# A change to a kernel

A Trainium2 kernel in Tile. Each change is traced through the code before it is run; then its result is given, and at the end why.

## The inputs

The reference program's inputs, by name, type and shape:

~~~text
L0_attn_x: float32 [4, 2048, 256]
L0_attn_w_qkv: float32 [768, 256]
L0_attn_w_out: float32 [256, 256]
L0_ffn_w_router: float32 [8, 256]
L0_ffn_w_gate: float32 [512, 256]
L0_ffn_w_down: float32 [8, 256, 512]
L0_c: float32 [4, 256]
L0_wmod: float32 [256, 1536]
~~~

## The kernel

This version passes the check below.

~~~python
import math
from contextlib import ExitStack
import concourse.bass as bass
import concourse.tile as tile
from concourse import mybir
from concourse.masks import make_identity, make_upper_triangular
from concourse._compat import with_exitstack
F32 = mybir.dt.float32
AF = mybir.ActivationFunctionType
ALU = mybir.AluOpType
AX = mybir.AxisListType
P = 128
NB, L, D = 4, 2048, 256
DH = 16
NE = 8
HID = 512
N = NB * L
CAP = math.ceil(N / NE * 1.25)
G = 512
NT = G // P
GPB = L // G
NH = D // P
HPH = P // DH
NF = HID // P
LN_EPS = 1e-5
DEN_EPS = 1e-6
GATE_EPS = 1e-6
I32 = mybir.dt.int32
SLOTS = NE * CAP
O_SMALL = D + NH * 32
O_CW, O_TOK, O_GB, W = HID, HID + NE, HID + NE + 4, HID + NE + 4 + D
FAR = 65536.0
HB = 3
TPE = CAP // P
BLOCKS = [(0, TPE % 4)] * (TPE % 4 > 0) + [(i, 4) for i in range(TPE % 4, TPE, 4)]
@with_exitstack
def adaln_block(ctx: ExitStack, tc, x, wqkvT, woutT, wrT, wgT, wdT, cT, wmod, out):
    nc = tc.nc
    PSUM = bass.MemoryType.PSUM
    const = ctx.enter_context(tc.tile_pool(name="const", bufs=1))
    ps = ctx.enter_context(tc.tile_pool(name="ps", bufs=3, space=PSUM))
    tokens = ctx.enter_context(ExitStack())
    xpool = tokens.enter_context(tc.tile_pool(name="xpool", bufs=5))
    def bank(name):
        return ps.tile([P, 512], F32, tag="bank", name=name)
    xg = x.rearrange("(g j p) d -> g p j d", p=P, j=NT)
    og = out.rearrange("(g j p) d -> g p j d", p=P, j=NT)
    xs = {}
    def load_x(g):
        xs[g] = xpool.tile([P, NT, D], F32, tag="x", name=f"x_{g}")
        nc.sync.dma_start(xs[g], xg[g])
    ident = const.tile([P, P], F32, name="ident")
    tri = const.tile([P, P], F32, name="tri")
    bd = const.tile([P, 2, DH], F32, name="bd")
    mod32 = const.tile([P, 32], F32, name="mod32")
    ones = const.tile([P, P], F32, name="ones")
    ones_g = const.tile([P, G], F32, name="ones_g")
    hsel = const.tile([P, HPH], F32, name="hsel")
    par = const.tile([P, 2], F32, name="par")
    tri8 = const.tile([P, NE, NE], F32, name="tri8")
    hpick = const.tile([P, NH, 32], F32, name="hpick")
    spread = const.tile([P, NH * HPH, DH], F32, name="spread")
    mhalf = const.tile([P, 2 * NT], F32, name="mhalf")
    vpads = [const.tile([P, NT, D // 32, 3, DH], F32, name=f"vpad{i}") for i in range(2)]
    slots = tc.dram_tile([SLOTS, W], F32, name="slots")
    mod_d = tc.dram_tile([NB, 2, D], F32, name="mod_d")
    free = const.tile([P, O_GB], F32, name="free")
    tok0 = const.tile([P, NT], F32, name="tok0")
    cnt0 = const.tile([P, NE], F32, name="cnt0")
    last_slot = const.tile([P, NE], F32, name="last_slot")
    choice = const.tile([P, 2], F32, name="choice")
    wqkv_sb = const.tile([P, NH, 3 * D], F32, name="wqkv_sb")
    wout_sb = const.tile([P, NH, D], F32, name="wout_sb")
    wr_sb = const.tile([P, NH, NE], F32, name="wr_sb")
    wg_sb = const.tile([P, NH, HID], F32, name="wg_sb")
    wr32 = const.tile([P, NH, 32], F32, name="wr32")
    modc = const.tile([P, 4, NH, NB], F32, name="modc")
    modr = const.tile([P, NB, 2, D], F32, name="modr")
    ps_sc = tokens.enter_context(tc.tile_pool(name="ps_sc", bufs=1, space=PSUM))
    ps_o = tokens.enter_context(tc.tile_pool(name="ps_o", bufs=1, space=PSUM))
    w1 = tokens.enter_context(tc.tile_pool(name="w1", bufs=1))
    w2 = tokens.enter_context(tc.tile_pool(name="w2", bufs=2))
    w4 = tokens.enter_context(tc.tile_pool(name="w4", bufs=4))
    small = tokens.enter_context(tc.tile_pool(name="small", bufs=2))
    setup = ExitStack()
    sp = setup.enter_context(tc.tile_pool(name="setup", bufs=1))
    hrows = []
    def constants_first():
        nc.gpsimd.memset(mhalf, -0.5)
        make_identity(nc, ident)
        nc.gpsimd.memset(free, 0.0)
        nc.gpsimd.memset(free[:, O_TOK : O_TOK + 1], FAR)
    def constants_heads():
        nc.gpsimd.memset(ones_g, 1.0)
        nc.gpsimd.memset(hsel, 1.0)
        nc.gpsimd.affine_select(
            out=hsel, in_=hsel, compare_op=ALU.is_ge, fill=0.0, base=0,
            pattern=[[-DH, HPH]], channel_multiplier=1,
        )
        nc.gpsimd.affine_select(
            out=hsel, in_=hsel, compare_op=ALU.is_ge, fill=0.0, base=DH - 1,
            pattern=[[DH, HPH]], channel_multiplier=-1,
        )
        for q in range(2):
            nc.vector.tensor_reduce(par[:, q : q + 1], hsel[:, q::2], AX.X, ALU.add)
        nc.gpsimd.memset(hpick, 0.0)
        for h in range(NH):
            nc.gpsimd.tensor_copy(hpick[:, h, h * HPH : (h + 1) * HPH], hsel)
    def constants_spread():
        nc.vector.tensor_reduce(mod32, ident.rearrange("p (j e) -> p e j", e=32), AX.X, ALU.add)
        nc.gpsimd.tensor_copy(spread, mod32[:, : NH * HPH].unsqueeze(2).to_broadcast([P, NH * HPH, DH]))
    def constants_last():
        make_upper_triangular(nc, tri, 1.0, diag=True)
        nc.gpsimd.tensor_copy(bd, par.unsqueeze(2).to_broadcast([P, 2, DH]))
        nc.gpsimd.memset(ones, 1.0)
        nc.gpsimd.memset(wr32, 0.0)
        nc.gpsimd.tensor_copy(wr32[:, :, :NE], wr_sb)
        nc.gpsimd.memset(tri8, 1.0)
        nc.gpsimd.affine_select(
            out=tri8, in_=tri8, compare_op=ALU.is_gt, fill=0.0, base=0,
            pattern=[[1, NE], [-1, NE]], channel_multiplier=0,
        )
        nc.gpsimd.iota(
            tok0, pattern=[[P, NT]], base=0, channel_multiplier=1, allow_small_or_imprecise_dtypes=True
        )
        nc.gpsimd.iota(
            last_slot, pattern=[[CAP, NE]], base=CAP - 1, channel_multiplier=0, allow_small_or_imprecise_dtypes=True
        )
        nc.gpsimd.iota(
            choice, pattern=[[1, 2]], base=0, channel_multiplier=0, allow_small_or_imprecise_dtypes=True
        )
        nc.gpsimd.memset(cnt0, 0.0)
        nc.gpsimd.tensor_scalar(cnt0[:1, :], last_slot[:1, :], float(-CAP), None, ALU.add)
    c_sb = sp.tile([P, NH, NB], F32, name="c_sb")
    wmod_sb = sp.tile([P, NH, 6 * D], F32, name="wmod_sb")
    sc = sp.tile([P, NH, NB], F32, name="sc")
    def load_all():
        wm = wmod.rearrange("(k p) m -> p k m", p=P)
        nc.scalar.dma_start(c_sb, cT.rearrange("(k p) b -> p k b", p=P))
        load_x(0)
        nc.scalar.dma_start(wmod_sb[:, :, : 2 * D], wm[:, :, : 2 * D])
        nc.sync.dma_start(wqkv_sb, wqkvT.rearrange("(k p) m -> p k m", p=P))
        nc.scalar.dma_start(wmod_sb[:, :, 2 * D :], wm[:, :, 2 * D :])
        load_x(1)
        nc.scalar.dma_start(wout_sb, woutT.rearrange("(k p) m -> p k m", p=P))
        nc.scalar.dma_start(wr_sb, wrT.rearrange("(k p) m -> p k m", p=P))
        nc.sync.dma_start(wg_sb, wgT.rearrange("(k p) m -> p k m", p=P))
        load_x(2)
    def silu_c():
        th = sp.tile([P, NH, NB], F32, name="th_c")
        nc.scalar.activation(th, c_sb, AF.Tanh, scale=0.5)
        nc.vector.scalar_tensor_tensor(sc, th, 1.0, c_sb, ALU.add, ALU.mult)
        nc.vector.tensor_scalar(sc, sc, 0.5, None, ALU.mult)
    def modulation_columns(which, at):
        pc = bank(f"pc_{at}")
        for i, m in enumerate(which):
            for h in range(NH):
                o = (i * NH + h) * NB
                for k in range(NH):
                    nc.tensor.matmul(
                        pc[:, o : o + NB],
                        wmod_sb[:, k, m * D + h * P : m * D + (h + 1) * P],
                        sc[:, k, :],
                        start=(k == 0),
                        stop=(k == NH - 1),
                    )
        n = NH * NB
        for i in range(2):
            nc.vector.tensor_scalar(
                modc[:, at + i].rearrange("p h b -> p (h b)"), pc[:, i * n : (i + 1) * n], float(i), None, ALU.add
            )
    mod_rows = sp.tile([NB, 2, D], F32, name="mod_rows")
    def row_products(i, pair):
        pg = bank(f"pg_{i}")
        for n, m in enumerate(pair):
            for k in range(NH):
                nc.tensor.matmul(
                    pg[:NB, n * D : (n + 1) * D], sc[:, k, :], wmod_sb[:, k, m * D : (m + 1) * D],
                    start=(k == 0), stop=(k == NH - 1),
                )
        return pg
    def gate_rows(pg):
        sgn = sp.tile([NB, 2 * D], F32, name="sgn")
        neg = sp.tile([NB, 2 * D], F32, name="neg")
        nc.vector.tensor_scalar(sgn, pg[:NB, :], 0.0, 2.0, ALU.is_ge, ALU.mult)
        nc.vector.tensor_scalar(neg, pg[:NB, :], -1.0, 0.25, ALU.mult, ALU.max)
        nc.vector.tensor_tensor(neg, neg, pg[:NB, :], ALU.max)
        nc.vector.scalar_tensor_tensor(
            mod_rows.rearrange("b a d -> b (a d)"), sgn, -1.0, neg, ALU.add, ALU.mult
        )
        nc.sync.dma_start(mod_d, mod_rows)
        for i in range(2):
            for b in range(NB):
                nc.sync.dma_start(modr[:, b, i, :], mod_d[b : b + 1, i, :].to_broadcast([P, D]))
    def token_rows():
        setup.close()
        hpool = tokens.enter_context(tc.tile_pool(name="hpool", bufs=1))
        for i in range(HB):
            hr = hpool.tile([P, NT, W], F32, name=f"hrow{i}")
            nc.gpsimd.memset(hr[:, :, O_TOK:O_GB], 0.0)
            hrows.append(hr)
    def after(later, earlier):
        for e in earlier:
            tc.add_manual_dep(
                later.ins, e.ins.name, mybir.DependencyInfo(mybir.DependencyClass.Sync, mybir.DependencyReason.DATA),
                reason="rows in DRAM",
            )
    def apart(inst, group, join=True):
        tc.declare_no_dep(inst.ins, group=group, query=mybir.DependencyQuery.ANY_SYNC, reason="different rows")
        if join:
            tc.add_to_no_dep_group(group, inst.ins)
    G_ = {}
    def sums(g):
        xn = G_["xna", g] = w1.tile([P, NT, D], F32, tag="xna", name=f"xna_{g}")
        sm = small.tile([P, NT], F32, tag="suma", name=f"suma_{g}")
        for j in range(NT):
            nc.scalar.activation(xn[:, j, :], xs[g][:, j, :], AF.Identity, accum_out=sm[:, j : j + 1])
        nm = G_["nm"] = small.tile([P, 2 * NT], F32, tag="nm", name=f"nm_{g}")
        nc.gpsimd.tensor_scalar(nm[:, NT:], sm, -1.0 / D, None, ALU.mult)
    def second_moments(g):
        nm = G_.setdefault("nm", None)
        if nm is None:
            nm = G_["nm"] = small.tile([P, 2 * NT], F32, tag="nm", name=f"nm2_{g}")
        mv = small.tile([P, NT, 2], F32, tag="mvm", name=f"mvm_{g}")
        for j in range(NT):
            nc.vector.bn_aggr(mv[:, j, :], G_["stm"][:, j, :])
        ve = G_["ve"] = small.tile([P, 2 * NT], F32, tag="ve", name=f"ve_{g}")
        nc.gpsimd.tensor_scalar(ve[:, :NT], mv[:, :, 1], LN_EPS, None, ALU.add)
        nc.gpsimd.tensor_scalar(nm[:, :NT], mv[:, :, 0], -1.0, None, ALU.mult)
    def squares(a):
        xn, nm = G_["xna", a], G_["nm"]
        sq = G_["sq", a] = small.tile([P, NT], F32, tag="sqa", name=f"sqa_{a}")
        for j in range(NT):
            nc.scalar.activation(
                xn[:, j, :], xs[a][:, j, :], AF.Square, bias=nm[:, NT + j : NT + j + 1],
                accum_out=sq[:, j : j + 1],
            )
    def deviations(m, a):
        if a is not None and ("sq", a) not in G_:
            squares(a)
        nm = G_.pop("nm")
        ve = G_.pop("ve", None)
        lo, hi = 0 if m is not None else NT, 2 * NT if a is not None else NT
        if ve is None:
            ve = small.tile([P, 2 * NT], F32, tag="ve", name=f"vea_{a}")
        if a is not None:
            nc.gpsimd.tensor_scalar(ve[:, NT:], G_.pop(("sq", a)), 1.0 / D, LN_EPS, ALU.mult, ALU.add)
        rstd = small.tile([P, 2 * NT], F32, tag="rstd", name=f"rstd_{m}_{a}")
        nc.gpsimd.tensor_tensor(rstd[:, lo:hi], ve[:, lo:hi], mhalf[:, lo:hi], ALU.pow)
        nmr = small.tile([P, 2 * NT], F32, tag="nmr", name=f"nmr_{m}_{a}")
        nc.gpsimd.tensor_tensor(nmr[:, lo:hi], nm[:, lo:hi], rstd[:, lo:hi], ALU.mult)
        G_["ns", "m"] = nmr[:, :NT], rstd[:, :NT]
        G_["ns", "a"] = nmr[:, NT:], rstd[:, NT:]
    def stats(g, j, src):
        if j == 0:
            G_["stm"] = small.tile([P, NT, 6], F32, tag="stm", name=f"stm_{g}")
        nc.vector.bn_stats(G_["stm"][:, j, :], src[:, j, :])
    def spread_of(part, which="m"):
        g, j0, n = part
        st = G_["stm"]
        mv = small.tile([P, NT, 2], F32, tag="mvm", name=f"mvm_{g}_{j0}")
        for j in range(n):
            nc.vector.bn_aggr(mv[:, j, :], st[:, j0 + j, :])
        ve = small.tile([P, NT], F32, tag="vem", name=f"vem_{g}_{j0}")
        nc.gpsimd.tensor_scalar(ve[:, :n], mv[:, :n, 1], LN_EPS, None, ALU.add)
        rstd = small.tile([P, NT], F32, tag="rstdm", name=f"rstdm_{g}_{j0}")
        nc.gpsimd.tensor_tensor(rstd[:, :n], ve[:, :n], mhalf[:, :n], ALU.pow)
        nm = small.tile([P, NT], F32, tag="nmm", name=f"nmm_{g}_{j0}")
        nc.gpsimd.tensor_scalar(nm[:, :n], mv[:, :n, 0], -1.0, None, ALU.mult)
        nmr = small.tile([P, NT], F32, tag="nmrm", name=f"nmrm_{g}_{j0}")
        nc.gpsimd.tensor_tensor(nmr[:, :n], nm[:, :n], rstd[:, :n], ALU.mult)
        G_["ns", which] = nmr, rstd
    def normalise(part, which, src, dst):
        g, j0, n = part
        nmr, rstd = G_.pop(("ns", which))
        for j in range(n):
            nc.scalar.activation(
                dst[:, j0 + j, :], src[:, j0 + j, :], AF.Identity, bias=nmr[:, j : j + 1], scale=rstd[:, j : j + 1]
            )
    def to_features(part, which, m):
        g, j0, n = part
        b = g // GPB
        xn = G_.pop(("xna", g)) if which == "a" else G_["xnm", g]
        hT = w1.tile([P, NH, G], F32, tag=f"hT{which}", name=f"hT{which}_{g}_{j0}", bufs=1 if which == "a" else 2)
        for h in range(NH):
            pt = bank(f"pt{which}_{g}_{h}_{j0}")
            for j in range(n):
                nc.tensor.transpose(pt[:, j * P : (j + 1) * P], xn[:, j0 + j, h * P : (h + 1) * P], ident)
            nc.scalar.activation(
                hT[:, h, : n * P], pt[:, : n * P], AF.Identity,
                bias=modc[:, m, h, b : b + 1], scale=modc[:, m + 1, h, b : b + 1],
            )
        G_[f"hT{which}", g if which == "a" else part] = hT
    def project(g, name, h, o, bufs, later=False):
        if h == 0:
            G_[name, g] = w2.tile([P, NH, G], F32, tag=name, name=f"{name}_{g}", bufs=bufs)
        hT, dst = G_["hTa", g], G_[name, g]
        pq = bank(f"p{name}_{g}_{h}")
        for k in range(NH):
            nc.tensor.matmul(
                pq, wqkv_sb[:, k, o + h * P : o + (h + 1) * P], hT[:, k, :], start=(k == 0), stop=(k == NH - 1)
            )
        ex = w2.tile([P, G], F32, tag="ex", name=f"ex{name}_{g}_{h}")
        nc.scalar.activation(ex, pq, AF.Exp)
        nc.scalar.activation(dst[:, h, :], pq, AF.Relu)
        if later:
            G_["ex", g, h] = ex
            return None
        return nc.vector.scalar_tensor_tensor(dst[:, h, :], ex, 1.0, dst[:, h, :], ALU.min, ALU.add)
    def finish_keys(g):
        for h in range(NH):
            kT, ex = G_["k", g], G_.pop(("ex", g, h))
            nc.vector.scalar_tensor_tensor(kT[:, h, :], ex, 1.0, kT[:, h, :], ALU.min, ALU.add)
    def values(g, j):
        hT, vp = G_["hTa", g], vpads[g % 2]
        pv = bank(f"pv_{g}_{j}")
        for i in range(2):
            for k in range(NH):
                nc.tensor.matmul(
                    pv[:, i * D : (i + 1) * D],
                    hT[:, k, (j + i) * P : (j + i + 1) * P],
                    wqkv_sb[:, k, 2 * D : 3 * D],
                    start=(k == 0),
                    stop=(k == NH - 1),
                )
        for i in range(2):
            nc.scalar.copy(
                vp[:, j + i, :, 0::2, :],
                pv[:, i * D : (i + 1) * D].rearrange("p (a q e) -> p a q e", q=2, e=DH),
            )
    def keys_by_token(g):
        kT = G_["k", g]
        kk = G_["kk", g] = w2.tile([P, NT, NH, P], F32, tag="kk", name=f"kk_{g}")
        for j in range(0, NT, 2):
            pk = bank(f"pk_{g}_{j}")
            for i in range(2):
                for h in range(NH):
                    nc.tensor.transpose(
                        pk[:, (i * NH + h) * P : (i * NH + h + 1) * P],
                        kT[:, h, (j + i) * P : (j + i + 1) * P],
                        ident,
                    )
            inst = nc.scalar.copy(kk[:, j : j + 2].rearrange("p j h s -> p (j h s)"), pk)
        return inst
    def running_keys(g, hs):
        kT = G_["k", g]
        if 0 in hs:
            G_["zc", g] = w2.tile([P, NH, G], F32, tag="zc", name=f"zc_{g}")
            G_["qs", g] = w2.tile([P, NH, G], F32, tag="qs", name=f"qs_{g}")
        zc = G_["zc", g]
        for h in hs:
            nc.vector.tensor_tensor_scan(
                zc[:, h, :], ones_g, kT[:, h, :],
                0.0 if g % GPB == 0 else G_["zc", g - 1][:, h, G - 1 : G],
                ALU.mult, ALU.add,
            )
            nc.gpsimd.tensor_tensor(G_["qs", g][:, h, :], zc[:, h, :], G_["q", g][:, h, :], ALU.mult)
    def denominators(g):
        zq = G_["qs", g]
        pd = bank(f"pd_{g}")[:, :P]
        for h in range(NH):
            for j in range(NT):
                nc.tensor.matmul(
                    pd[32 * j : 32 * j + 32, :], hpick[:, h, :], zq[:, h, j * P : (j + 1) * P],
                    start=(h == 0), stop=(h == NH - 1),
                )
        den = small.tile([P, P], F32, tag="den", name=f"den_{g}")
        nc.vector.tensor_scalar(den, pd, DEN_EPS, None, ALU.max)
        rden = small.tile([P, P], F32, tag="rden", name=f"rden_{g}")
        inst = nc.vector.reciprocal(rden, den)
        G_["rden", g] = rden
        return inst
    def scaled_q(g):
        rden, qT = G_.pop(("rden", g)), G_.pop(("q", g))
        qs = G_["qs", g]
        pr = ps_sc.tile([P, 4, NH, 2, P], F32, tag="psc", name=f"pr_{g}")
        for h in range(NH):
            for j in range(NT):
                nc.tensor.matmul(
                    pr[:, j, h, 0, :],
                    spread[32 * j : 32 * j + 32, h * HPH : (h + 1) * HPH, :].rearrange("p a e -> p (a e)"),
                    rden[32 * j : 32 * j + 32, :],
                    start=True, stop=True,
                )
        for h in range(NH):
            nc.vector.tensor_tensor(
                qs[:, h, :].rearrange("p (j t) -> p j t", t=P), qT[:, h, :].rearrange("p (j t) -> p j t", t=P),
                pr[:, :, h, 0, :], ALU.mult,
            )
    def heads_apart(g, hs=tuple(range(NH))):
        qs = G_["qs", g]
        if 0 in hs:
            G_["qeo", g] = w2.tile([P, NH, 2, G], F32, tag="qeo", name=f"qeo_{g}")
        qeo = G_["qeo", g]
        for h in hs:
            for q in range(2):
                nc.scalar.activation(qeo[:, h, q, :], qs[:, h, :], AF.Copy, scale=par[:, q : q + 1])
    def scores(g, j):
        kT, qeo = G_["k", g], G_["qeo", g]
        cols = slice(j * P, (j + 1) * P)
        psc = ps_sc.tile([P, 4, NH, 2, P], F32, tag="psc", name=f"psc_{g}_{j}")
        for h in range(NH):
            for a in range(4):
                r = 32 * a
                nc.tensor.matmul(
                    psc[:, a, h], kT[r : r + 32, h, cols], qeo[r : r + 32, h, :, cols],
                    start=True, stop=True,
                )
        for m in range(2):
            at = w4.tile([P, 2 * NH * 2, P], F32, tag="at", name=f"at_{g}_{j}_{m}")
            masked = nc.vector.tensor_tensor(
                at,
                psc[:, 2 * m : 2 * m + 2].rearrange("p i h q t -> p (i h q) t"),
                tri.unsqueeze(1).to_broadcast([P, 2 * NH * 2, P]),
                ALU.mult,
            )
            G_["at", g, j, m] = at.rearrange("p (i h q) t -> p i h q t", i=2, h=NH)
        return masked
    def keep_state(g, j):
        both, vp = G_["po"], vpads[g % 2]
        for h in range(NH):
            for a in range(4):
                nc.tensor.matmul(
                    both[32 * a : 32 * a + 32, D + 32 * h : D + 32 * h + 32],
                    G_["kk", g][:, j, h, 32 * a : 32 * a + 32], vp[:, j, h * 4 + a, 0::2, :],
                    start=True, stop=True,
                )
    def take_out(last, g, j):
        lo = 0 if last is not None else D
        hi = D + 32 * NH if g is not None else D
        both = w2.tile([P, D + 32 * NH], F32, tag="both", name=f"both_{g}_{j}")
        nc.scalar.copy(both[:, lo:hi], G_["po"][:, lo:hi])
        if last is not None:
            G_[("oT",) + last] = both[:, :D].rearrange("p (h t) -> p h t", h=NH)
        if g is None:
            return
        add = both[:, D:]
        if g % GPB == 0 and j == 0:
            G_["s_acc"] = add
        elif g % GPB == 0 and j == 1:
            s_acc = w1.tile([P, NH * 32], F32, tag="s_acc", name=f"s_acc_{g}")
            nc.gpsimd.tensor_tensor(s_acc, G_["s_acc"], add, ALU.add)
            G_["s_acc"] = s_acc
        else:
            nc.gpsimd.tensor_tensor(G_["s_acc"], G_["s_acc"], add, ALU.add)
        s_msk = w2.tile([P, NH, 2, DH], F32, tag="s_msk", name=f"s_msk_{g}_{j}")
        nc.gpsimd.tensor_tensor(
            s_msk, G_["s_acc"].rearrange("p (h q e) -> p h q e", h=NH, q=2),
            bd.unsqueeze(1).to_broadcast([P, NH, 2, DH]), ALU.mult,
        )
        G_["s_new"] = s_msk
    def out_bank(name):
        G_["po"] = ps_o.tile([P, 512], F32, tag="po", name=name)
    def from_state(g, j):
        out_bank(f"po_{g}_{j}")
        po = G_["po"]
        if g % GPB == 0 and j == 0:
            return
        for h in range(NH):
            for a in range(4):
                r = slice(32 * a, 32 * a + 32)
                nc.tensor.matmul(
                    po[r, h * P : (h + 1) * P], G_["s_old"][r, h].rearrange("p q e -> p (q e)"),
                    G_["qs", g][r, h, j * P : (j + 1) * P],
                    start=(h == 0), stop=False,
                )
    def attend(g, j):
        po, vp = G_["po"], vpads[g % 2]
        att = [G_.pop(("at", g, j, m)) for m in range(2)]
        first = g % GPB == 0 and j == 0
        for h in range(NH):
            for q in range(2):
                for a in range(4):
                    nc.tensor.matmul(
                        po[32 * a : 32 * a + 32, h * P : (h + 1) * P],
                        vp[:, j, h * 4 + a, q : q + 2, :],
                        att[a // 2][:, a % 2, h, q, :],
                        start=(first and q == 0),
                        stop=(q == 1 and (first or h == NH - 1)),
                    )
    def gated_out(b):
        wob = G_["wob", b] = w2.tile([P, NH, D], F32, tag="wob", name=f"wob_{b}")
        for h in range(NH):
            nc.gpsimd.tensor_tensor(wob[:, h, :], wout_sb[:, h, :], modr[:, b, 0, :], ALU.mult)
    def project_out(g, j):
        wob, oT, xt = G_["wob", g // GPB], G_.pop(("oT", g, j)), xs[g]
        pw = bank(f"pw_{g}_{j}")
        for h in range(NH):
            nc.tensor.matmul(pw[:, :D], oT[:, h, :], wob[:, h, :], start=(h == 0), stop=(h == NH - 1))
        nc.vector.tensor_tensor(xt[:, j, :], xt[:, j, :], pw[:, :D], ALU.add)
        stats(g, j, xt)
    to_slots, added = [], [[] for _ in range(NE + 1)]
    def second_norm(part):
        g, j0, n = part
        b, hr = g // GPB, hrows[g % HB]
        if j0 == 0:
            if g % GPB < HB:
                nc.gpsimd.tensor_copy(hr[:, :, O_GB : O_GB + D], modr[:, b, 1, :].unsqueeze(1).to_broadcast([P, NT, D]))
            nc.gpsimd.tensor_scalar(hr[:, :, O_TOK], tok0, float(g * G), None, ALU.add)
            G_["xnm", g] = w1.tile([P, NT, D], F32, tag="xnm", name=f"xnm_{g}")
        normalise(part, "m", xs[g], G_["xnm", g])
    def hidden(part, *tiles):
        g, j0, n = part
        hT, hr = G_["hTm", part], hrows[g % HB]
        for j in tiles:
            ph = bank(f"ph_{g}_{j0 + j}")
            for k in range(NH):
                nc.tensor.matmul(
                    ph, hT[:, k, j * P : (j + 1) * P], wg_sb[:, k, :], start=(k == 0), stop=(k == NH - 1)
                )
            th = w1.tile([P, HID], F32, tag="th", name=f"th_{g}_{j0 + j}")
            nc.scalar.activation(th, ph, AF.Tanh, scale=0.5)
            nc.vector.scalar_tensor_tensor(hr[:, j0 + j, :HID], th, 1.0, ph, ALU.add, ALU.mult)
    def logits(part):
        g, j0, n = part
        hT = G_["hTm", part]
        pl = bank(f"pl_{g}_{j0}")
        for k in range(NH):
            for j in range(n):
                nc.tensor.matmul(
                    pl[32 * j : 32 * j + 32, :P], wr32[:, k, :], hT[:, k, j * P : (j + 1) * P],
                    start=(k == 0), stop=(k == NH - 1),
                )
        lgT = small.tile([P, P], F32, tag="lgT", name=f"lgT_{g}_{j0}")
        nc.scalar.copy(lgT[: 32 * n, :], pl[: 32 * n, :P])
        G_["lgT", part] = lgT
    state = {}
    def logits_by_token(part, beside=False):
        g, j0, n = part
        lt = G_["po"][:, O_SMALL : O_SMALL + P] if beside else bank(f"lt_{g}_{j0}")
        G_["lt", part] = lt
        nc.tensor.transpose(lt[:, : 32 * n], G_.pop(("lgT", part))[: 32 * n, :], ident[: 32 * n, : 32 * n])
    def exponentials(part):
        g, j0, n = part
        if ("lt", part) not in G_:
            logits_by_token(part)
        lt = G_.pop(("lt", part))
        lg = lt[:, : 32 * n].rearrange("p (j e) -> p j e", j=n)[:, :, :NE]
        def tile_(name, shape, **kw):
            return small.tile([P, NT] + shape, F32, tag=name, name=f"{name}_{g}_{j0}", **kw)[:, :n]
        def wide(t):
            return t.unsqueeze(2).to_broadcast([P, n, NE])
        mx = tile_("mx", [])
        nc.vector.tensor_reduce(mx, lg, AX.X, ALU.max)
        gt_ = tile_("gates", [NE])
        nc.vector.tensor_tensor(gt_, lg, wide(mx), ALU.subtract)
        nc.scalar.activation(gt_, gt_, AF.Exp)
        G_["gates", part] = gt_
    def ranks(part, count=nc.gpsimd, meanwhile=None):
        if ("gates", part) not in G_:
            exponentials(part)
        if meanwhile is not None:
            meanwhile()
        g, j0, n = part
        gt_ = G_.pop(("gates", part))
        def tile_(name, shape, **kw):
            return small.tile([P, NT] + shape, F32, tag=name, name=f"{name}_{g}_{j0}", **kw)[:, :n]
        def wide(t):
            return t.unsqueeze(2).to_broadcast([P, n, NE])
        sm = tile_("sm", [])
        nc.vector.tensor_reduce(sm, gt_, AX.X, ALU.add)
        nc.vector.reciprocal(sm, sm)
        nc.vector.tensor_tensor(gt_, gt_, wide(sm), ALU.mult)
        shape = [P, n, NE, NE]
        other = gt_.unsqueeze(2).to_broadcast(shape)
        own = gt_.unsqueeze(3).to_broadcast(shape)
        ahead = tile_("ahead", [NE, NE], bufs=1)
        nc.vector.tensor_tensor(ahead, other, own, ALU.is_gt)
        tie = tile_("tie", [NE, NE], bufs=1)
        nc.vector.tensor_tensor(tie, other, own, ALU.is_equal)
        nc.vector.tensor_tensor(tie, tie, tri8.unsqueeze(1).to_broadcast(shape), ALU.mult)
        nc.vector.tensor_tensor(ahead, ahead, tie, ALU.add)
        mask = tile_("mask", [NE])
        rank = tile_("rank", [NE])
        nc.vector.tensor_reduce(rank, ahead, AX.X, ALU.add)
        nc.vector.tensor_scalar(mask, rank, 1.5, None, ALU.is_lt)
        cnt = small.tile([P, NT + 1, NE], F32, tag="cnt", name=f"cnt_{g}_{j0}")
        if "cnt" not in state:
            count.tensor_copy(cnt[:, 0, :], cnt0)
        else:
            count.tensor_copy(cnt[:, 0, :], state["cnt"])
        for j in range(n):
            count.tensor_tensor(cnt[:, j + 1, :], cnt[:, j, :], mask[:, j, :], ALU.add)
        state["cnt"] = cnt[:, n, :]
        G_["route", part] = gt_, mask, rank, cnt
    def positions(part):
        g, j0, n = part
        gt_, mask, rank, cnt = G_["route", part]
        pp = bank(f"pp_{g}_{j0}")
        nc.tensor.matmul(pp[:, : n * NE], tri, mask.rearrange("p j e -> p (j e)"), start=True, stop=False)
        nc.tensor.matmul(
            pp[:, : n * NE], ones, cnt[:, :n, :].rearrange("p j e -> p (j e)"), start=False, stop=True
        )
        pos = small.tile([P, NT * NE], F32, tag="pos", name=f"pos_{g}_{j0}")
        nc.scalar.copy(pos[:, : n * NE], pp[:, : n * NE])
        G_["pos", part] = pos
    def dispatch(part):
        g, j0, n = part
        gt_, mask, rank, cnt = G_.pop(("route", part))
        hr, pp = hrows[g % HB], G_.pop(("pos", part))[:, : n * NE]
        def tile_(name, shape):
            return small.tile([P, NT] + shape, F32, tag=name, name=f"{name}_{g}_{j0}")[:, :n]
        def wide(t):
            return t.unsqueeze(2).to_broadcast([P, n, NE])
        within = tile_("keep", [NE])
        pos = pp.rearrange("p (j e) -> p j e", e=NE)
        nc.vector.tensor_tensor(within, pos, last_slot.unsqueeze(1).to_broadcast([P, n, NE]), ALU.is_le)
        slot = tile_("slot", [NE])
        nc.vector.scalar_tensor_tensor(slot, within, -FAR, pos, ALU.mult, ALU.add)
        nc.vector.tensor_tensor(within, within, mask, ALU.mult)
        nc.vector.tensor_tensor(gt_, gt_, within, ALU.mult)
        s2 = tile_("s2", [])
        nc.vector.tensor_reduce(s2, gt_, AX.X, ALU.add)
        nc.vector.tensor_scalar(s2, s2, GATE_EPS, None, ALU.add)
        nc.vector.reciprocal(s2, s2)
        nc.vector.scalar_tensor_tensor(
            hr[:, j0 : j0 + n, O_CW : O_CW + NE], gt_, 0.5, wide(s2), ALU.mult, ALU.mult
        )
        idx = small.tile([P, 2, NT], I32, tag="idx", name=f"idx_{g}_{j0}")
        sel = small.tile([P, 2, NT, NE], F32, tag="sel", name=f"sel_{g}_{j0}")[:, :, :n, :]
        own_slot = small.tile([P, 2, NT], F32, tag="own_slot", name=f"own_slot_{g}_{j0}")
        both = [P, 2, n, NE]
        nc.vector.tensor_tensor(
            sel, rank.unsqueeze(1).to_broadcast(both), choice.unsqueeze(2).unsqueeze(3).to_broadcast(both),
            ALU.is_equal,
        )
        nc.vector.tensor_tensor(sel, sel, slot.unsqueeze(1).to_broadcast(both), ALU.mult)
        nc.vector.tensor_reduce(own_slot[:, :, :n], sel, AX.X, ALU.add)
        nc.vector.tensor_scalar(idx[:, :, :n], own_slot[:, :, :n], FAR, None, ALU.add)
        G_["idx", part] = idx
    def free_slots(i, then):
        for e in range(NE):
            at = e * CAP + i * P
            init = nc.sync.dma_start(slots[at : at + P, :O_GB], free)
            apart(init, "to_slots", join=False)
            after(init, [then])
    def send(part, lo, hi):
        g, j0, n = part
        idx, hr = G_["idx", part], hrows[g % HB]
        for i in range(lo, hi):
            j, c = divmod(i, 2)
            row = nc.gpsimd.indirect_dma_start(
                out=slots[:, :],
                out_offset=bass.IndirectOffsetOnAxis(ap=idx[:, c, j : j + 1], axis=0),
                in_=hr[:, j0 + j, :],
                in_offset=None,
                bounds_check=SLOTS - 1,
                oob_is_err=False,
            )
            apart(row, "to_slots")
            to_slots.append(row)
    blocks = [(e, i, n) for e in range(NE) for i, n in BLOCKS]
    rows, wds, toks, hids = {}, {}, {}, {}
    def load_weights(e):
        wds[e] = e3.tile([P, NF, D], F32, tag="wd", name=f"wd_{e}")
        nc.scalar.dma_start(wds[e], wdT[:, e * D : (e + 1) * D].rearrange("(f p) d -> p f d", p=P))
    def load_rows(b):
        e, i, n = blocks[b]
        rows[b] = e7.tile([P, 4, W], F32, tag="rows", name=f"rows_{b}")
        at = e * CAP + i * P
        src = slots[at : at + n * P, :].rearrange("(j p) w -> p j w", p=P)
        if b == 0:
            for j in range(n):
                load = (nc.scalar if j % 2 else nc.sync).dma_start(rows[b][:, j, :HID], src[:, j, :HID])
                after(load, to_slots)
            after(nc.sync.dma_start(rows[b][:, :n, HID:], src[:, :, HID:]), to_slots)
            return
        load = nc.sync.dma_start(rows[b][:, :n, :], src)
        after(load, to_slots)
    def numbers(b):
        e, i, n = blocks[b]
        toks[b] = e7.tile([P, 4], I32, tag="tok", name=f"tok_{b}")
        nc.vector.tensor_copy(toks[b][:, :n], rows[b][:, :n, O_TOK])
    def tile_features(b, j):
        if j == 0:
            hids[b] = e2.tile([P, NF, G], F32, tag="hid", name=f"hid_{b}")
        pt = bank(f"pte_{b}_{j}")
        for f in range(NF):
            nc.tensor.transpose(pt[:, f * P : (f + 1) * P], rows[b][:, j, f * P : (f + 1) * P], ident)
        nc.scalar.copy(hids[b][:, :, j * P : (j + 1) * P], pt.rearrange("p (f t) -> p f t", t=P))
    def down(b, j):
        e, i, n = blocks[b]
        pe = ps_e.tile([P, 512], F32, tag="pe", name=f"pe_{b}_{j}")
        for f in range(NF):
            nc.tensor.matmul(
                pe[:, :D], hids[b][:, f, j * P : (j + 1) * P], wds[e][:, f, :],
                start=(f == 0), stop=(f == NF - 1),
            )
        y = e7.tile([P, D], F32, tag="y", name=f"y_{b}_{j}")
        nc.vector.scalar_tensor_tensor(
            y, pe[:, :D], rows[b][:, j, O_CW + e : O_CW + e + 1], rows[b][:, j, O_GB : O_GB + D],
            ALU.mult, ALU.mult,
        )
        put = nc.gpsimd.indirect_dma_start(
            out=out[:, :],
            out_offset=bass.IndirectOffsetOnAxis(ap=toks[b][:, j : j + 1], axis=0),
            in_=y,
            in_offset=None,
            bounds_check=N - 1,
            oob_is_err=False,
            compute_op=ALU.add,
        )
        after(put, added[e])
        apart(put, f"expert_{e}")
        added[e + 1].append(put)
    NG = N // G
    ET = mybir.EngineType
    with tc.manual_schedule(engines={ET.PE, ET.Activation, ET.DVE, ET.Pool}):
        def first_norm(g):
            G_["xna", g] = w1.tile([P, NT, D], F32, tag="xna", name=f"xna_{g}")
            for j in range(NT):
                stats(g, j, xs[g])
            spread_of((g, 0, NT), "a")
        load_all()
        constants_first()
        silu_c()
        first_norm(0)
        modulation_columns((0, 1), 0)
        normalise((0, 0, NT), "a", xs[0], G_["xna", 0])
        constants_heads()
        for vp in vpads:
            nc.vector.memset(vp, 0.0)
        to_features((0, 0, NT), "a", 0)
        constants_spread()
        free_slots(0, project(0, "k", 0, D, 2))
        project(0, "k", 1, D, 2)
        project(0, "q", 0, 0, 1)
        running_keys(0, (0,))
        project(0, "q", 1, 0, 1)
        running_keys(0, (1,))
        first_norm(1)
        values(0, 0)
        gates = row_products(0, (2, 5))
        constants_last()
        normalise((1, 0, NT), "a", xs[1], G_["xna", 1])
        denominators(0)
        values(0, 2)
        scaled_q(0)
        heads_apart(0)
        gate_rows(gates)
        to_features((1, 0, NT), "a", 0)
        free_slots(1, keys_by_token(0))
        out_bank("po_first")
        last = None
        for s in range(NG * NT + 1):
            g, j = divmod(s, NT)
            tail = s >= (NG - 1) * NT
            nxt = g + 1 if g + 1 < NG else None
            nrm = g + 2 if g + 2 < NG else None
            far = g + 3 if g + 3 < NG else None
            prv = (g - 1, 0, NT) if g >= 1 and not tail else None
            old = (g - 2, 0, NT) if g >= 2 and not tail else None
            early = g == NG - 2
            def done(last=last):
                if last is not None:
                    project_out(*last)
                    if last[1] == NT - 1:
                        added[0].append(nc.sync.dma_start(og[last[0]], xs[last[0]]))
            if g < NG:
                masked = scores(g, j)
                if 4 + s < TPE:
                    free_slots(4 + s, masked)
            if prv is not None and j == (2 if early else 3):
                logits(prv)
            if prv is not None and j == 2 and not early:
                second_norm(prv)
            if not tail and j == 0 and s > 0 and nrm is not None:
                squares(nrm)
            if not tail and j == 3 and far is not None:
                sums(far)
            if last is not None:
                attend(*last)
            grow = g < NG and not (g % GPB == GPB - 1 and j == NT - 1)
            if grow:
                keep_state(g, j)
            if last is not None or grow:
                take_out(last, g if grow else None, j)
            if tail:
                p13, p14 = (NG - 3, 0, NT), (NG - 2, 0, NT)
                p15a, p15b = (NG - 1, 0, 2), (NG - 1, 2, 2)
                t = s - (NG - 1) * NT
                if t == 0:
                    done()
                    spread_of(p14)
                    positions(p13)
                    dispatch(p13)
                    hidden(p13, 2, 3)
                elif t == 1:
                    second_norm(p14)
                    done()
                    send(p13, 0, 4)
                elif t == 2:
                    to_features(p14, "m", 2)
                    done()
                    logits(p14)
                    send(p13, 4, 6)
                    spread_of(p15a)
                    send(p13, 6, 8)
                    hidden(p14, 0)
                    exponentials(p14)
                    second_norm(p15a)
                elif t == 3:
                    done()
                    hidden(p14, 1)
                    ranks(p14)
                    to_features(p15a, "m", 2)
                else:
                    done()
                    spread_of(p15b)
                    positions(p14)
                    logits(p15a)
                    logits_by_token(p15a)
                    dispatch(p14)
                    send(p14, 0, 4)
                    hidden(p14, 2, 3)
                    second_norm(p15b)
                    to_features(p15b, "m", 2)
                    ranks(p15a, nc.vector)
                    logits(p15b)
                    logits_by_token(p15b)
                    hidden(p15a, 0, 1)
                    positions(p15a)
                    exponentials(p15b)
                    hidden(p15b, 0, 1)
                    dispatch(p15a)
                    send(p14, 4, 8)
                    send(p15a, 0, 4)
                    ranks(p15b, nc.vector)
                    positions(p15b)
                    dispatch(p15b)
                    send(p15b, 0, 4)
            if old is not None and j == 3 and not early:
                send(old, 0, 3)
            if s == 0:
                free_slots(2, project(1, "k", 0, D, 2))
                free_slots(3, project(1, "k", 1, D, 2))
                gated_out(0)
                sums(2)
                load_x(3)
            elif s == 2:
                modulation_columns((3, 4), 2)
                token_rows()
            if tail:
                pass
            elif j == 0:
                if g >= 3:
                    send((g - 3, 0, NT), 3, 6)
                if nxt is not None:
                    project(nxt, "q", 0, 0, 1)
                done()
                if prv is not None:
                    second_moments(prv[0])
                if nxt is not None:
                    project(nxt, "q", 1, 0, 1)
                if nrm is not None or prv is not None:
                    deviations(g - 1 if prv is not None else None, nrm)
                if nxt is not None:
                    running_keys(nxt, (0,))
                if old is not None:
                    hidden(old, 0)
            elif j == 1:
                if nxt is not None:
                    keys_by_token(nxt)
                if early:
                    second_norm(prv)
                done()
                if old is not None:
                    positions(old)
                if nxt is not None:
                    running_keys(nxt, (1,))
                if nrm is not None:
                    normalise((nrm, 0, NT), "a", xs[nrm], G_["xna", nrm])
                if nxt is not None:
                    values(nxt, 0)
                    values(nxt, 2)
                if old is not None:
                    hidden(old, 1)
                if early:
                    hidden(old, 2, 3)
                    to_features(prv, "m", 2)
                    dispatch(old)
                if g + 4 < NG:
                    load_x(g + 4)
            elif j == 2:
                if g >= 3:
                    send((g - 3, 0, NT), 6, 8)
                if nxt is not None:
                    denominators(nxt)
                if early:
                    logits_by_token(prv)
                    send(old, 0, 4)
                if nrm is not None:
                    to_features((nrm, 0, NT), "a", 0)
                done()
                if old is not None and not early:
                    hidden(old, 2)
                if nxt is not None:
                    scaled_q(nxt)
                if early:
                    ranks(prv)
                elif old is not None:
                    dispatch(old)
                if prv is not None and not early:
                    to_features(prv, "m", 2)
            else:
                if nxt is not None:
                    heads_apart(nxt, (0,))
                if nrm is not None:
                    project(nrm, "k", 0, D, 2, later=True)
                if nxt is not None:
                    heads_apart(nxt, (1,))
                if old is not None and not early:
                    hidden(old, 3)
                if prv is not None and not early:
                    logits_by_token(prv, beside=True)
                    ranks(prv, meanwhile=done)
                else:
                    done()
                if early:
                    send(old, 4, 8)
                    hidden(prv, 0, 1)
                if nrm is not None:
                    project(nrm, "k", 1, D, 2, later=True)
                if nrm is not None:
                    finish_keys(nrm)
                if g % GPB == GPB - 1 and g + 1 < NG:
                    gated_out(g // GPB + 1)
            last = None
            if g < NG:
                from_state(g, j)
                G_["s_old"] = G_.get("s_new")
                last = (g, j)
    tokens.close()
    ps_e = ctx.enter_context(tc.tile_pool(name="ps_e", bufs=5, space=PSUM))
    e2 = ctx.enter_context(tc.tile_pool(name="e2", bufs=2))
    e3 = ctx.enter_context(tc.tile_pool(name="e3", bufs=3))
    e7 = ctx.enter_context(tc.tile_pool(name="e7", bufs=7))
    nb, per = len(blocks), len(BLOCKS)
    with tc.manual_schedule(engines={ET.PE, ET.Activation, ET.DVE, ET.Pool}):
        for e in range(2):
            load_weights(e)
        for b in range(2 * per):
            load_rows(b)
        for b in range(2):
            numbers(b)
        tiles = [(b, j) for b in range(nb) for j in range(blocks[b][2])]
        for t in tiles[:2]:
            tile_features(*t)
        for i, (b, j) in enumerate(tiles):
            if j == 0 and b >= per and b % per == 0 and b + per < nb:
                load_weights(blocks[b + per][0])
                for k in range(per):
                    load_rows(b + per + k)
            down(b, j)
            if i + 2 < len(tiles):
                tile_features(*tiles[i + 2])
            if j == 0 and b + 2 < nb:
                numbers(b + 2)
def kernel(L0_attn_x, L0_attn_w_qkv, L0_attn_w_out, L0_ffn_w_router, L0_ffn_w_gate, L0_ffn_w_down, L0_c, L0_wmod):
    import numpy as np
    import concourse.bacc as bacc
    from concourse.bass_utils import run_bass_kernel_spmd
    def arr(a):
        return np.ascontiguousarray(np.asarray(a))
    ins = {
        "x": arr(L0_attn_x).reshape(N, D),
        "wqkvT": arr(np.asarray(L0_attn_w_qkv).T),
        "woutT": arr(np.asarray(L0_attn_w_out).T),
        "wrT": arr(np.asarray(L0_ffn_w_router).T),
        "wgT": arr(np.asarray(L0_ffn_w_gate).T),
        "wdT": arr(np.asarray(L0_ffn_w_down).transpose(2, 0, 1)).reshape(HID, NE * D),
        "cT": arr(np.asarray(L0_c).T),
        "wmod": arr(L0_wmod),
    }
    nc = bacc.Bacc("TRN2", target_bir_lowering=False, num_devices=1)
    aps = [
        nc.dram_tensor(f"in_{name}_dram", a.shape, mybir.dt.from_np(a.dtype), kind="ExternalInput").ap()
        for name, a in ins.items()
    ]
    o = nc.dram_tensor("out_0_dram", (N, D), F32, kind="ExternalOutput").ap()
    with tile.TileContext(nc) as tc:
        adaln_block(tc, *aps, o)
    r = run_bass_kernel_spmd(nc, [{f"in_{n}_dram": a for n, a in ins.items()}], core_ids=[0])
    return r.results[0]["out_0_dram"].reshape(NB, L, D)
~~~

## The check

Each version is built for the chip and then run in the instruction-level simulator with its race detector on. The run must end, and the outputs must be finite and agree with the reference within bounds. A version can fail by a data race, a semaphore race, a deadlock, NaN or inf, wrong values, a read of memory that it has not written, or a refusal by the build. The simulator fills memory that was never written with NaN and refuses most reads of bytes that still belong to an earlier tile. Tile gives a tile its slot at its first write; tiles of one tag take their slots in the order in which the code first writes them, while other ready work may be reordered; a deadlock over slots is found when the kernel is built. The race detector takes semaphore waits and drains, with what follows from them, as order. Queue order serves between TensorE's matmuls and transposes, except in the row-tile case below; on another engine it does not order a compute instruction's write after an earlier compute instruction's read, whatever the distance. It also counts as data races, when nothing orders them, two engines on one PSUM bank and 32-partition quadrant, reads included; two matmuls from different row tiles of one tiling mode into one bank and quadrant; and two Pool instructions in which different Q7 cores both read or both write the same 16 partitions, the cores being counted from each operand's start partition. A wait on an engine's compute instruction covers its earlier compute instructions. Most reads of SBUF or PSUM bytes last written under another tensor's name are refused, padding included.

## Change 1, to the kernel above

~~~diff
--- before.py
+++ after.py
@@ -281,7 +281,11 @@
         g, j0, n = part
         b = g // GPB
         xn = G_.pop(("xna", g)) if which == "a" else G_["xnm", g]
-        hT = w1.tile([P, NH, G], F32, tag=f"hT{which}", name=f"hT{which}_{g}_{j0}", bufs=1 if which == "a" else 2)
+        if g == NG - 1 and j0 > 0:
+            hT = w2.tile([P, NH, G], F32, tag="q", name=f"hT{which}_{g}_{j0}", bufs=1)
+        else:
+            bufs = 1 if which == "a" else 2
+            hT = w1.tile([P, NH, G], F32, tag=f"hT{which}", name=f"hT{which}_{g}_{j0}", bufs=bufs)
         for h in range(NH):
             pt = bank(f"pt{which}_{g}_{h}_{j0}")
             for j in range(n):
@@ -499,11 +503,11 @@
             nc.gpsimd.tensor_scalar(hr[:, :, O_TOK], tok0, float(g * G), None, ALU.add)
             G_["xnm", g] = w1.tile([P, NT, D], F32, tag="xnm", name=f"xnm_{g}")
         normalise(part, "m", xs[g], G_["xnm", g])
-    def hidden(part, *tiles):
+    def hidden(part, *tiles, banks=None):
         g, j0, n = part
         hT, hr = G_["hTm", part], hrows[g % HB]
         for j in tiles:
-            ph = bank(f"ph_{g}_{j0 + j}")
+            ph = bank(f"ph_{g}_{j0 + j}") if banks is None else banks.pop(0)
             for k in range(NH):
                 nc.tensor.matmul(
                     ph, hT[:, k, j * P : (j + 1) * P], wg_sb[:, k, :], start=(k == 0), stop=(k == NH - 1)
@@ -796,36 +800,40 @@
                     send(p13, 4, 6)
                     spread_of(p15a)
                     send(p13, 6, 8)
-                    hidden(p14, 0)
                     exponentials(p14)
                     second_norm(p15a)
+                    hidden(p14, 0)
                 elif t == 3:
                     done()
-                    hidden(p14, 1)
+                    to_features(p15a, "m", 2)
                     ranks(p14)
-                    to_features(p15a, "m", 2)
                 else:
                     done()
                     spread_of(p15b)
+                    free_banks = ps_sc.tile([P, 4, HID], F32, tag="psc", name="ph_last")
+                    banks = [free_banks[:, i % 4, :] for i in range(7)]
                     positions(p14)
                     logits(p15a)
                     logits_by_token(p15a)
                     dispatch(p14)
+                    second_norm(p15b)
+                    hidden(p14, 1, banks=banks)
                     send(p14, 0, 4)
-                    hidden(p14, 2, 3)
-                    second_norm(p15b)
+                    exponentials(p15a)
                     to_features(p15b, "m", 2)
+                    hidden(p14, 2, banks=banks)
                     ranks(p15a, nc.vector)
                     logits(p15b)
                     logits_by_token(p15b)
-                    hidden(p15a, 0, 1)
+                    hidden(p14, 3, banks=banks)
+                    send(p14, 4, 8)
                     positions(p15a)
                     exponentials(p15b)
-                    hidden(p15b, 0, 1)
+                    hidden(p15a, 0, 1, banks=banks)
                     dispatch(p15a)
-                    send(p14, 4, 8)
                     send(p15a, 0, 4)
                     ranks(p15b, nc.vector)
+                    hidden(p15b, 0, 1, banks=banks)
                     positions(p15b)
                     dispatch(p15b)
                     send(p15b, 0, 4)
@@ -876,7 +884,6 @@
                 if old is not None:
                     hidden(old, 1)
                 if early:
-                    hidden(old, 2, 3)
                     to_features(prv, "m", 2)
                     dispatch(old)
                 if g + 4 < NG:
@@ -892,10 +899,12 @@
                 if nrm is not None:
                     to_features((nrm, 0, NT), "a", 0)
                 done()
-                if old is not None and not early:
+                if old is not None:
                     hidden(old, 2)
                 if nxt is not None:
                     scaled_q(nxt)
+                if early:
+                    hidden(old, 3)
                 if early:
                     ranks(prv)
                 elif old is not None:
~~~

### Trace

1. The diff, hunk by hunk.
- `to_features`: for `g == NG - 1 and j0 > 0`, `hT` comes from `w2`, tag `"q"`, `bufs=1`; otherwise `w1`, tag `hTa` or `hTm`, as before.
- `hidden`: gains keyword `banks`; if given, `ph` is `banks.pop(0)`.
- Tail: `hidden(p14, 0)` moves after `second_norm(p15a)`. At t == 3, `to_features(p15a)` precedes `ranks(p14)` and `hidden(p14, 1)` leaves. At t == 4 a new `ps_sc` tile `ph_last`, tag `psc`, gives seven views. `second_norm(p15b)`, `exponentials(p15a)`, the hidden calls and `send(p14, 4, 8)` are reordered.
- `j == 1`, early: `hidden(old, 2, 3)` removed.
- `j == 2`: `hidden(old, 2)` also when early, and `hidden(old, 3)` when early, before `ranks(prv)`.

2. Tag `"q"`: is `q_15` still live when p15b takes its slot? `q_15` is written at g = 14, j = 0 and read by `running_keys(15, ...)` at j = 0 and 1, then by `scaled_q(15)` at j = 2, which pops it. `to_features(p15b)` runs at s = 64, and no `q` is projected during the tail. The shape is the same, [128, 2, 512] F32, so the slot does not grow. ACT writes columns 0..255 for each h (n = 2); `logits` and `hidden` read j = 0, 1, the same columns. No byte of `q_15` is read under the new name. `NG` is bound in the enclosing function before the first call.

3. Tag `hTm`, two slots. At g = 14: p12 was written at g = 13, j = 2 and is now held to `hidden(old, 3)` at j = 2. p13 is written at j = 1 and needs p11's slot, whose last read is `hidden(p11, 3)` at g = 13, j = 3. p14 (t = 2) takes p12's slot. p15a (t = 3) takes p13's, last read by `hidden(p13, 2, 3)` at t = 0. p14 then lives to t = 4 and p15a to `hidden(p15a, 0, 1)`; p15b needs neither slot. No wait points forward.

4. Early sends. At g = 14, `send(old, 0, 4)` comes before the moved hidden calls. Does it read unwritten rows? `divmod(i, 2)` for i = 0..3 gives j = 0, 1, written by `hidden(old, 0)` and `hidden(old, 1)` at j = 0 and 1 of the loop. `send(old, 4, 8)` at j = 3 takes rows 2 and 3, which are written at j = 2. The `not early` test on `hidden(old, 3)` at j = 3 prevents a second write. The rows are complete before each send.

5. Tag `bank`, three slots, at g = 14, j = 2. `logits_by_token(prv)` writes `lt`, and its reader is `exponentials(prv)` inside `ranks(prv)`. Between them come `pw` from `done()`, `ph` for tile 2, and `ph` for tile 3. That is a fourth bank while `lt` is held. Does tile 3 need `lt`'s slot? If slots were a strict ring it would, and the DVE product of tile 3 stands before `exponentials`, which would be a cycle. The old tail settles this: there `lt` of p15a was followed by two `ph` and two `pt` banks before `ranks(p15a)` read it, and that version builds. Slots are therefore taken from whichever are free. Here `pw` is freed by the add in `project_out`, earlier on DVE, so tile 3 can take it. `scaled_q` between them uses `psc`, not `bank`.

6. `lt` in the tail. For p15a, between `logits_by_token(p15a)` and `exponentials(p15a)` the only call that writes PSUM is `hidden(p14, 1, banks=banks)`, which draws from `psc`. For p15b, of tag `bank` only `pp` from `positions(p15a)` intervenes. `pt` banks of `to_features(p15b)` now come after `lt` of p15a is read. Pressure is lower than before.

7. `ph_last`. Size: 4 × 512 × 4 = 8192 bytes per partition; `psc` is 4 × 2 × 2 × 128 × 4 = 8192 bytes, so `ps_sc` stays four banks beside three and one. The previous `psc` tile is `psc_15_3`, read by the DVE mask multiply at s = 63; s = 64 makes no scores. The first hidden matmul waits for that release, which also orders the scores' row tiles against the full-height matmuls. Each view is [128, 512], exactly one bank, as the Trainium skill's PSUM page requires for one matmul.

8. Pops: p14 tiles 1, 2, 3 take banks 0, 1, 2; p15a takes 3 and 0; p15b takes 1 and 2. Seven pops, seven views. On reuse of bank 0, is the PE write ordered behind the tanh read (ACT) and the product read (DVE) of p14 tile 1? Both are accesses of one tile, so the access history orders the overwrite behind them. Within one tile the DVE product needs `th`, so ACT and DVE do not read the bank together. `start=(k == 0)` starts a fresh sum, and each bank holds one group at a time, so clearing bits over the bank harms no open sum. DVE reads only `ph` from PSUM.

9. Tail rows. `send(p14, 0, 4)` follows hidden 0 (t = 2), hidden 1 and `dispatch(p14)`. `send(p14, 4, 8)` follows hidden 2 and 3. `send(p15a, 0, 4)` follows `hidden(p15a, 0, 1)` and `dispatch(p15a)`; p15b likewise, on rows 2 and 3. All rows have data, weights and an index.

10. Small tags, two slots. `gates`: p15a is written after `dispatch(p14)`; p15b then takes p14's slot while p15a lives. `idx` of p15a takes p13's slot, sent by t = 2; that of p15b takes p14's, whose eight sends are already issued. `mask`, `rank` and `cnt` keep their order: `ranks(p15b)` follows `dispatch(p15a)`. `th` has one slot, each tanh waiting on an earlier DVE product. No cycle.

11. Normalisation. `spread_of(p15b)` sets `("ns", "m")` after p15a popped its own at t = 2; `second_norm(p15b)` pops it and writes `xnm_15` rows 2, 3 before `to_features(p15b)` reads them. At t = 3, `to_features(p15a)` reads rows 0, 1 from t = 2. Neither depends on `ranks(p14)`, so the swap is neutral.

12. Weighing: no certain fault was found. The riskiest new access is the fourth bank at g = 14, j = 2, closed by the add in `project_out` that frees `pw`. Next is the reuse of banks 0 to 2 of `ph_last`, closed by tracking within that one tile. The forecast is that the version passes.

Verdict before the run: it passes the check (chance of passing: 90 in 100).

### Result

The version passed the check. It also gave the right result on a Trainium2 chip.

## Why change 1 passed

A near version deadlocked:

~~~text
DeadlockException: Deadlock detected!
Tile hTm_15_2_7997 (needed by I-8001, InstActivation from kernel.py::289) is waiting for a slot of tag 'hTm' of pool 'w1' (bufs=2); all of that tag's slots are held by hTm_14_0_7753, hTm_15_0_7867.
If the tiles on a line above must be live at the same time, raise bufs= for their tag or give some of them another tag.
  line 986, in kernel: with tile.TileContext(nc) as tc:
~~~

From that version to this one:

~~~diff
--- before.py
+++ after.py
@@ -282,5 +282,9 @@
         b = g // GPB
         xn = G_.pop(("xna", g)) if which == "a" else G_["xnm", g]
-        hT = w1.tile([P, NH, G], F32, tag=f"hT{which}", name=f"hT{which}_{g}_{j0}", bufs=1 if which == "a" else 2)
+        if g == NG - 1 and j0 > 0:
+            hT = w2.tile([P, NH, G], F32, tag="q", name=f"hT{which}_{g}_{j0}", bufs=1)
+        else:
+            bufs = 1 if which == "a" else 2
+            hT = w1.tile([P, NH, G], F32, tag=f"hT{which}", name=f"hT{which}_{g}_{j0}", bufs=bufs)
         for h in range(NH):
             pt = bank(f"pt{which}_{g}_{h}_{j0}")
~~~

The delicate point is the first write of p15b's `hT`. Tag `hTm` has two slots, and at t == 4 both are live: p14's tile is read up to `hidden(p14, 3, banks=banks)` and p15a's up to `hidden(p15a, 0, 1, banks=banks)`. Both calls now stand after `to_features(p15b, "m", 2)`. The earlier kernel called `hidden(p14, 2, 3)` first, so p14's slot was free by then.

The near version kept the third tile in `hTm`. Its message says `hTm_15_2_7997` waits while `hTm_14_0_7753` and `hTm_15_0_7867` hold the slots. The likely cycle: `logits(p15b)` needs the waiting tile and precedes `hidden(p14, 3, ...)` on TensorE, which must run before p14's slot is released.

The line `hT = w2.tile([P, NH, G], F32, tag="q", ...)` ends this. `q_15` is last read by `scaled_q(15)` at g = 14, j = 2, no `q` is projected in the tail, and the shape is equal. The rule, that a first write waits for a free slot of its tag, is stated by the check and shown by the message.

The trace in hindsight. Steps 2 and 3 decided it: `q` is dead after `scaled_q`, and "p15b needs neither slot" while p14 and p15a stay live in `hTm`. One argument, in step 5, does not hold, though its conclusion does.

Step 12 puts the fourth bank at g = 14, j = 2 first; the near run shows that the `hTm` slots were the place that broke, which step 12 does not name although steps 2 and 3 close it. Step 5 infers from the old tail's order that slots are not a strict ring; the four later banks there (two `ph`, two `pt`) recount correctly, but the inference does not follow. With a strict ring the first `pt` there would only wait for `lt`, whose DVE reads stand behind the two `ph` products and wait for no `pt`, so that version would build either way. What bears out the conclusion is the pass itself: at g = 14, j = 2 the DVE product of tile 3 stands before `exponentials(prv)`, and the build found no deadlock. The seven pops over banks 0, 1, 2, 3, 0, 1, 2 recount correctly too. The pass settles, for this build, the doubts over banks and reuse of `ph_last`.

To carry over. When matmuls that read a tile are moved after the first write of a later tile of the same tag, count the tiles live at that write against `bufs`; if a tile is moved to another tag instead, find that tag's last reader.
